# A change to a kernel

A Trainium2 kernel in raw Bass. Each change is traced through the code before it is run; then its result is given, and at the end why.

## The inputs

From the reference program:

~~~python
kernel_name = 'mk_xattn_ffn_d2_seqx_r4_1cfae7'
~~~

The reference program's inputs, by name, type and shape:

~~~text
x: float32 [4, 512, 512]
ctx_1024: float32 [4, 512, 256]
L0_xattn_Wq: float32 [128, 256]
L0_xattn_bq: float32 [128]
L0_xattn_Wk: float32 [128, 256]
L0_xattn_bk: float32 [128]
L0_ffn_w_router: float32 [512]
L0_ffn_wq: float32 [512, 2048]
L0_ffn_bq: float32 [2048]
L0_ffn_wk: float32 [512, 1024]
L0_ffn_bk: float32 [1024]
L0_ffn_wv: float32 [512, 1024]
L0_ffn_bv: float32 [1024]
L0_ffn_wo: float32 [2048, 512]
L0_ffn_w_gate: float32 [512, 2048]
L0_ffn_w_up: float32 [512, 2048]
L0_ffn_w_down: float32 [2048, 512]
L0_ffn_ln1_w: float32 [512]
L0_ffn_ln2_w: float32 [512]
L1_xattn_Wq: float32 [512, 512]
L1_xattn_bq: float32 [512]
L1_xattn_Wk: float32 [256, 512]
L1_xattn_bk: float32 [512]
L1_xattn_Wv: float32 [256, 512]
L1_xattn_bv: float32 [512]
L1_xattn_Wkv_dca: float32 [256, 1024]
L1_xattn_bkv_dca: float32 [1024]
L1_xattn_qn_w: float32 [32]
L1_xattn_qn_b: float32 [32]
L1_xattn_kn_w: float32 [32]
L1_xattn_kn_b: float32 [32]
L1_xattn_kn_dca_w: float32 [32]
L1_xattn_kn_dca_b: float32 [32]
L1_xattn_Wo: float32 [512, 512]
L1_xattn_bo: float32 [512]
L1_ffn_gate_w: float32 [512, 32]
L1_ffn_w_gate: float32 [32, 512, 352]
L1_ffn_w_up: float32 [32, 512, 352]
L1_ffn_w_down: float32 [32, 352, 512]
L1_ffn_sw_gate: float32 [512, 704]
L1_ffn_sw_up: float32 [512, 704]
L1_ffn_sw_down: float32 [704, 512]
~~~

## The kernel

This version passes the check below. Parts that the changes do not touch are left out, as marked.

~~~python
from contextlib import ExitStack
import numpy as np
import concourse.bass as bass
from concourse import mybir
F32 = mybir.dt.float32
F32R = mybir.dt.float32r
I32 = mybir.dt.int32
U32 = mybir.dt.uint32
ALU = mybir.AluOpType
ACT = mybir.ActivationFunctionType
AX = mybir.AxisListType
P = 128
B, S, D = 4, 512, 512
TOK = B * S
NT = TOK // P
# ... lines 16 to 23 left out
def sems(nc, c, prefix, names):
    made = [nc.alloc_semaphore(prefix + n) for n in names.split()]
    c.of_stage += made
    return made
# ... lines 28 to 43 left out
def load_constants(nc, c):
    with ExitStack() as stack:
        ctx_rows = sbuf(nc, stack, "ctx_rows", [P, 2, JT, CTX])
        const_loaded, ctx_even, ctx_odd, turned, copied = sems(
# ... lines 48 to 77 left out
def map_attention(nc, c):
    with ExitStack() as stack:
# ... lines 80 to 93 left out
        w_loaded, w_turned, w_copied = sems(nc, c, "a_", "w_loaded w_turned w_copied")
        x_loaded = sems(nc, c, "a_", " ".join(f"x_loaded{b}" for b in range(B)))
        var_ready, rstd_ready, xln_ready, xln_turned, xlnT_ready = sems(
            nc, c, "a_", "var_ready rstd_ready xln_ready xln_turned xlnT_ready")
        qk_ready, qkT_ready, energy_ready, max_ready, exp_ready, prob_ready = sems(
            nc, c, "a_", "qk_ready qkT_ready energy_ready max_ready exp_ready prob_ready")
        prob_turned, attT_ready, mixed, added, dve_chain = sems(
# ... lines 101 to 274 left out
def token_choice_ffn(nc, c):
# ... lines 276 to 284 left out
    with ExitStack() as kept:
# ... lines 286 to 294 left out
        heads_loaded, = sems(nc, c, "b_", "heads_loaded")
        with ExitStack() as stack:
            hs = sbuf(nc, stack, "b_hs", [P, NT, D])
# ... lines 298 to 315 left out
            router_loaded, loaded, var_ready, rstd_ready, score_ready, score_turned, score_T_ready, score_stored, scores_spread = sems(
                nc, c, "b_", "router_loaded loaded var_ready rstd_ready score_ready score_turned score_T_ready score_stored scores_spread")
            chosen_ready, slot_counted, hot_ready, gathered, hot_turned, chain_dve, gate_ready, gate_exp = sems(
# ... lines 319 to 340 left out
            def _(dve):
# ... lines 342 to 345 left out
                with dve.Fori(0, B) as b:
                    tiles = [bass.ds(b * JT + j, 1) for j in range(JT)]
                    for t in tiles:
                        last = nc.vector.tensor_scalar(hs[:, t, :], c.X[:, t, :], mv[:, t, 0:1], rstd[:, t],
# ... lines 350 to 352 left out
                    for j, t in enumerate(tiles):
                        last = nc.vector.scalar_tensor_tensor(c.bank[4 + j][:].unsqueeze(1), hs[:, t, :], 1.0,
# ... lines 355 to 360 left out
                with dve.Fori(0, B) as b:
                    for j in range(JT):
                        t = bass.ds(b * JT + j, 1)
                        nc.vector.tensor_tensor(c.X[:, t, :], c.X[:, t, :], hs[:, t, :], ALU.add)
# ... lines 365 to 423 left out
            def _(pe):
# ... lines 425 to 431 left out
                for g in range(GROUPS):
                    for n in range(per):
                        t = g * per + n
                        nc.tensor.matmul(c.bank[g][:], slot_hot[:, t, :], hs[:, t, :], start=(n == 0), stop=(n == per - 1))
# ... lines 436 to 447 left out
        def rms_turned(stack, pre, row, sq, which):
            ms = sbuf(nc, stack, pre + "ms", [P, GROUPS])
            squared, ms_ready, r_ready, row_ready, turned, hT_ready, chained = sems(
# ... lines 451 to 477 left out
        with ExitStack() as stack:
# ... lines 479 to 491 left out
            wo_even, wo_odd, bias_loaded, projected, biased_ready, qk_ready, qk_turned, qkT_ready = sems(
                nc, c, "b_", "wo_even wo_odd bias_loaded projected biased_ready qk_ready qk_turned qkT_ready")
            scored, max_ready, exp_ready, prob_ready, prob_turned, probT_ready, valued, oT_ready, out_ready, added = sems(
                nc, c, "b_", "scored max_ready exp_ready prob_ready prob_turned probT_ready valued oT_ready out_ready added")
            wo_loaded = [wo_even, wo_odd]
            turn_ready, masked, inverted = sems(nc, c, "b_", "turn_ready masked inverted")
# ... lines 498 to 651 left out
        with ExitStack() as stack:
# ... lines 653 to 659 left out
            part_loaded = sems(nc, c, "b_", " ".join(f"part{n}_loaded" for n in range(PARTS)))
            gated, upped, silu_ready, mid_ready, mid_turned, midT_ready, out_ready = sems(
                nc, c, "b_", "gated upped silu_ready mid_ready mid_turned midT_ready mlp_ready")
            chain_dve, diff_ready, spread, landed = sems(nc, c, "b_", "chain3 diff_ready spread landed")
# ... lines 664 to 677 left out
            def _(dve):
# ... lines 679 to 694 left out
                for t in range(NT):
                    dve.wait_ge(spread, t + 1)
                    nc.vector.tensor_tensor(c.X[:, t, :], c.X[:, t, :], c.bank[t % 8][:], ALU.add).then_inc(landed, 1)
                    if t > 0:
                        row_stats(nc, dve, c, t - 1, landed, t)
                row_stats(nc, dve, c, NT - 1, landed, NT)
# ... lines 701 to 713 left out
            def _(pe):
# ... lines 715 to 747 left out
                for t in range(NT):
                    if t >= 8:
                        pe.wait_ge(landed, t - 7)
# ... lines 751 to 755 left out
def project_heads(nc, c):
# ... lines 757 to 759 left out
    with ExitStack() as stack:
# ... lines 761 to 781 left out
        q_loaded, loaded, kv_loaded, affine_loaded, var_ready, rstd_ready, rows_ready, rows_turned, rowsT_ready, ctx_ready = sems(
            nc, c, "x_", "q_loaded loaded kv_loaded affine_loaded var_ready rstd_ready rows_ready rows_turned rowsT_ready ctx_ready")
        q_weights_ready, kv_weights_ready, q_done, kv_done, q_copied, k_copied, hvar_ready, hrstd_ready, squared, dve_chain = sems(
            nc, c, "x_", "q_weights_ready kv_weights_ready q_done kv_done q_copied k_copied hvar_ready hrstd_ready squared dve_chain")
        q_scaled, k_scaled, zeroed, stored_even, stored_odd = sems(
# ... lines 787 to 963 left out
def context_attention(nc, c):
# ... lines 965 to 972 left out
    with ExitStack() as stack:
# ... lines 974 to 992 left out
        const_loaded, w_loaded, zeros_set, zeros_stored, sel_ready, blank_set = sems(
            nc, c, "y_", "const_loaded w_loaded zeros_set zeros_stored sel_ready blank_set")
        rows_even, rows_odd, v_even, v_odd = sems(nc, c, "y_", "rows_even rows_odd v_even v_odd")
        q_turned, k_turned, q_high, k_high, q_exact, k_exact, q_low, k_low = sems(
            nc, c, "y_", "q_turned k_turned q_high k_high q_exact k_exact q_low k_low")
        scored, max_ready, nmax_turned, nmaxT_ready, shifted, exp_ready, added_two, added_three = sems(
            nc, c, "y_", "scored max_ready nmax_turned nmaxT_ready shifted exp_ready added_two added_three")
        summed, sums_ready, inverted, scales_ready, main_valued, last_valued, main_scaled, last_scaled = sems(
            nc, c, "y_", "summed sums_ready inverted scales_ready main_valued last_valued main_scaled last_scaled")
        mixed, out_ready, added = sems(nc, c, "y_", "mixed out_ready added")
# ... lines 1003 to 1312 left out
TOPK = 6
# ... lines 1314 to 1316 left out
ROUTED_TILES = TOK * TOPK // P + E_
ROUTED_END = NT + ROUTED_TILES
TILES = ROUTED_END + NT
def route_tokens(nc, c, hs, slots, weights, tile_set, tiles_through):
    with ExitStack() as stack:
# ... lines 1322 to 1339 left out
        hot = sbuf(nc, stack, "r_hot", [P, TOPK, NT, E_])
# ... lines 1341 to 1344 left out
        slotsf = sbuf(nc, stack, "r_slotsf", [P, NT, TOPK])
# ... lines 1346 to 1353 left out
        loaded, var_ready, rstd_ready, rows_ready, rows_turned, rowsT_ready, gated, taken = sems(
            nc, c, "r_", "loaded var_ready rstd_ready rows_ready rows_turned rowsT_ready gated taken")
        exped, members_ready, counted, expert_ready, expert_turned, dve_chain, hs_stored, exp_ready, ones_set, hs_ready = sems(
# ... lines 1357 to 1359 left out
        def _(sp):
# ... lines 1361 to 1364 left out
            sp.dma_start(c.dram["d_hs"].rearrange("(t p) d -> p t d", p=P), hs[:]).then_inc(hs_stored, 16)
# ... lines 1366 to 1372 left out
        def _(dve):
# ... lines 1374 to 1376 left out
            with dve.Fori(0, B) as b:
# ... lines 1378 to 1382 left out
                for j in range(JT):
                    t = bass.ds(b * JT + j, 1)
                    last = nc.vector.tensor_scalar(hs[:, t, :], c.X[:, t, :], mv[:, t, 0:1], rstd[:, t],
# ... lines 1386 to 1415 left out
            link(nc.vector.reduce_sum(wsum[:], top[:, :, 0:TOPK], AX.X))
            link(nc.vector.reciprocal(wsum[:], wsum[:]))
            nc.vector.tensor_tensor(weights[:], top[:, :, 0:TOPK], wsum[:].unsqueeze(2).broadcast_to((P, NT, TOPK)), ALU.mult)
            wide = (P, NT, E_)
            for k in range(TOPK):
                last = nc.vector.tensor_tensor(hot[:, k], iota[:, 0:E_].unsqueeze(1).broadcast_to(wide),
                                               indexf[:, :, k:k + 1].broadcast_to(wide), ALU.is_equal)
            link(last)
            link(nc.vector.tensor_tensor(member[:], hot[:, 0], hot[:, 1], ALU.add))
            for k in range(2, TOPK):
                link(nc.vector.tensor_tensor(member[:], member[:], hot[:, k], ALU.add))
            link(nc.vector.memset(members_before[:, 0, :], 0.0))
            for t in range(1, NT):
                link(nc.vector.tensor_tensor(members_before[:, t, :], members_before[:, t - 1, :], member[:, t - 1, :], ALU.add))
            nc.vector.tensor_tensor(small[:], members_before[:, NT - 1, :], member[:, NT - 1, :], ALU.add).then_inc(members_ready, 1)
            dve.wait_ge(counted, 1)
            nc.vector.tensor_copy(place[:].rearrange("p t e -> p (t e)"), c.bank[5])
            link(nc.vector.tensor_copy(count[:], c.bank[6][:, 0:E_]))
            link(nc.vector.tensor_tensor(over[:], count[:].unsqueeze(2).broadcast_to((P, E_, NT)),
                                         steps[:].unsqueeze(1).broadcast_to((P, E_, NT)), ALU.is_gt))
            link(nc.vector.reduce_sum(tiles[:], over[:], AX.X))
            link(nc.vector.tensor_scalar(tiles[:], tiles[:], 1.0, None, ALU.max))
            link(nc.vector.tensor_tensor_scan(through[:], ones[:, 0:E_], tiles[:], 0.0, ALU.mult, ALU.add))
            link(nc.vector.tensor_tensor(first_slot[:], through[:], tiles[:], ALU.subtract))
            link(nc.vector.tensor_scalar(first_slot[:], first_slot[:], float(P), None, ALU.mult))
            link(nc.vector.tensor_scalar(small[:], through[:], part[:, 0:1], None, ALU.is_le, ALU.add, accum_out=expert_of[:]))
            nc.vector.tensor_scalar(expert_of[:], expert_of[:], float(E_ - 1), 1.0, ALU.min, ALU.add).then_inc(expert_ready, 1)
            link(nc.vector.tensor_tensor(place[:], place[:], first_slot[:].unsqueeze(1).broadcast_to(wide), ALU.add))
            for k in range(TOPK):
                link(nc.vector.tensor_tensor(work[:], hot[:, k], place[:], ALU.mult))
                link(nc.vector.reduce_sum(slotsf[:, :, k], work[:], AX.X))
            nc.vector.tensor_copy(slots[:], slotsf[:])
            nc.vector.tensor_scalar(tiles_through[:, 1:1 + E_], through[0:1, :], float(NT), None, ALU.add)
            nc.vector.memset(tiles_through[:, 0:1], NT)
            nc.vector.memset(tile_set[:, 0:NT], 0)
            nc.vector.memset(tile_set[:, ROUTED_END:], E_ + 1)
            dve.wait_ge(expert_turned, 1)
            nc.vector.tensor_copy(tile_set[:, NT:ROUTED_END], c.bank[7][0:1, 0:ROUTED_TILES])
        @block.scalar
        def _(act):
            with act.Fori(0, B) as b:
                act.wait_ge(rows_turned, b + 1)
                for k in range(CC):
                    last = nc.scalar.copy(rowsT[:, k, :], c.bank[k])
                last.then_inc(rowsT_ready, 1)
            act.wait_ge(taken, B)
            nc.scalar.activation(score[:], score[:], ACT.Exp).then_inc(exp_ready, 1)
        @block.tensor
        def _(pe):
            pe.wait_ge(loaded, 6 * 16)
            with pe.Fori(0, B) as b:
                pe.wait_ge(rows_ready, b + 1)
                for k in range(CC):
                    for j in range(JT):
                        last = nc.tensor.transpose(c.bank[k][:, j * P:(j + 1) * P], rows[:, j, k * P:(k + 1) * P], c.ident[:])
                last.then_inc(rows_turned, 1)
                pe.wait_ge(rowsT_ready, b + 1)
                for j in range(JT):
                    for k in range(CC):
                        last = nc.tensor.matmul(c.bank[4][:, j * E_:(j + 1) * E_], rowsT[:, k, j * P:(j + 1) * P], w_gate[:, k, :],
                                                start=(k == 0), stop=(k == CC - 1))
                last.then_inc(gated, 1)
            pe.wait_ge(ones_set, 1)
            pe.wait_ge(members_ready, 1)
            nc.tensor.matmul(c.bank[5], tri[:], member[:].rearrange("p t e -> p (t e)"), start=True, stop=False)
            nc.tensor.matmul(c.bank[5], ones[:], members_before[:].rearrange("p t e -> p (t e)"), start=False, stop=True)
            nc.tensor.matmul(c.bank[6][:, 0:E_], ones[:], small[:], start=True, stop=True).then_inc(counted, 1)
            pe.wait_ge(expert_ready, 1)
            nc.tensor.transpose(c.bank[7][0:1, 0:P], expert_of[:], c.ident[:]).then_inc(expert_turned, 1)
def expert_tiles(nc, c, hs, slots, weights, tile_set, tiles_through):
    ME = 3
    cuts = [0, P, 2 * P, M]
    LAST_M = M - 2 * P
    with ExitStack() as stack:
        ones = sbuf(nc, stack, "e_ones", [P, 1])
        gu_in = sbuf(nc, stack, "e_gu_in", [P, CC, 2 * M])
        d_in = sbuf(nc, stack, "e_d_in", [P, ME, D])
        gu_high, gu_low = [sbuf(nc, stack, f"e_gu_{part}", [P, 2, CC, 2 * M], F32R) for part in ("high", "low")]
        d_high, d_low = [sbuf(nc, stack, f"e_d_{part}", [P, 2, ME, D], F32R) for part in ("high", "low")]
        row = [sbuf(nc, stack, f"e_row{n}", [P, D]) for n in range(2)]
        rowT_high = [sbuf(nc, stack, f"e_rowT_high{n}", [P, CC, P], F32R) for n in range(2)]
        rowT_low = [sbuf(nc, stack, f"e_rowT_low{n}", [P, CC, P], F32R) for n in range(2)]
        silu = [sbuf(nc, stack, f"e_silu{n}", [P, M]) for n in range(2)]
        mid = [sbuf(nc, stack, f"e_mid{n}", [P, M]) for n in range(2)]
        midT_high = sbuf(nc, stack, "e_midT_high", [P, ME, P], F32R)
        midT_low = sbuf(nc, stack, "e_midT_low", [P, ME, P], F32R)
        y = [sbuf(nc, stack, f"e_y{n}", [P, D]) for n in range(2)]
        gathered = hs[:, 0:2 * TOPK].rearrange("p (s k) d -> p s k d", s=2)
        LAG = 4
        row_even, row_odd, y_even, y_odd, scattered = sems(nc, c, "e_", "row_even row_odd y_even y_odd scattered")
        gathered_even, gathered_odd, weighed, x_stored, sets_high = sems(
            nc, c, "e_", "gathered_even gathered_odd weighed x_stored sets_high")
        row_loaded, y_stored, gathered_in = [row_even, row_odd], [y_even, y_odd], [gathered_even, gathered_odd]
        gate_loaded, up_loaded, down_loaded, arrivals_seen, ones_set, high_ready, gate_split, up_split, down_split = sems(
            nc, c, "e_", "gate_loaded up_loaded down_loaded arrivals_seen ones_set high_ready gate_split up_split down_split")
        row_turned, rowT_high_ready, rowT_low_ready, gate_done, up_done, silu_ready, mid_ready, mid_turned = sems(
            nc, c, "e_", "row_turned rowT_high_ready rowT_low_ready gate_done up_done silu_ready mid_ready mid_turned")
        midT_high_ready, midT_low_ready, down_done, y_copied = sems(
            nc, c, "e_", "midT_high_ready midT_low_ready down_done y_copied")
        hs_tiles = c.dram["d_hs"].rearrange("(t p) d -> p t d", p=P)
        sorted_tiles = c.dram["d_sorted"].rearrange("(t p) d -> p t d", p=P)
        y_tiles = c.dram["d_y"].rearrange("(t p) d -> p t d", p=P)
        block = stack.enter_context(nc.Block())
        G, U, XT, HT, Y = [c.bank[0], c.bank[1]], [c.bank[2], c.bank[3]], c.bank[4], c.bank[5], [c.bank[6], c.bank[7]]
        @block.sync
        def _(sp):
            def load(n, gate, up, down, again=True):
                if again:
                    sp.wait_ge(gate_split, n)
                sp.dma_start(gu_in[:, :, 0:M], gate.rearrange("(k p) n -> p k n", p=P)).then_inc(gate_loaded, 16)
                if again:
                    sp.wait_ge(up_split, n)
                sp.dma_start(gu_in[:, :, M:2 * M], up.rearrange("(k p) n -> p k n", p=P)).then_inc(up_loaded, 16)
                if again:
                    sp.wait_ge(down_split, n)
                sp.dma_start(d_in[:, 0:2, :], down[0:2 * P, :].rearrange("(k p) n -> p k n", p=P)).then_inc(down_loaded, 16)
                sp.dma_start(d_in[0:LAST_M, 2, :], down[2 * P:M, :]).then_inc(down_loaded, 16)
            def shared(n, half, again=True):
                part = slice(half * M, (half + 1) * M)
                load(n, c.dram["L1_ffn_sw_gate"][:, part], c.dram["L1_ffn_sw_up"][:, part], c.dram["L1_ffn_sw_down"][part, :], again)
            def expert(e):
                load(e + 1, *(c.dram[w][bass.ds(e, 1)].rearrange("a k n -> (a k) n")
                              for w in ("L1_ffn_w_gate", "L1_ffn_w_up", "L1_ffn_w_down")))
            shared(0, 0, again=False)
            for e in range(2):
                expert(e)
            sp.wait_ge(scattered, NT * TOPK * 16)
            for par in range(2):
                sp.wait_ge(row_turned, NT - 1 + par)
                sp.dma_start(row[par][:].unsqueeze(1), sorted_tiles[:, par:par + 1, :]).then_inc(row_loaded[par], 16)
            with sp.Fori(2, E_) as e:
                expert(e)
            shared(E_ + 1, 1)
            for t in range(NT):
                sp.wait_ge(weighed, TOPK * (t + 1))
                sp.dma_start(c.out.rearrange("b (j p) d -> p (b j) d", p=P)[:, t, :], c.X[:, t, :]).then_inc(x_stored, 16)
            sp.wait_ge(x_stored, 16 * NT)
        @block.gpsimd
        def _(pool):
            def arrived(sem, n):
                pool.wait_ge(sem, n)
                pool.nop().then_inc(arrivals_seen, 1)
            def split(n, par):
                done = pool.value_load(tiles_through[0:1, bass.ds(n - 2, 1)], min_val=1, max_val=TILES)
                pool.wait_ge(up_done, done)
                arrived(gate_loaded, 16 * (n + 1))
                nc.gpsimd.tensor_tensor(gu_high[:, par, :, 0:M], gu_in[:, :, 0:M], ones[:].unsqueeze(2).broadcast_to((P, CC, M)), ALU.mult).then_inc(high_ready, 1)
                arrived(up_loaded, 16 * (n + 1))
                nc.gpsimd.tensor_tensor(gu_high[:, par, :, M:2 * M], gu_in[:, :, M:2 * M], ones[:].unsqueeze(2).broadcast_to((P, CC, M)), ALU.mult).then_inc(high_ready, 1)
                pool.wait_ge(high_ready, 3 * (n - 2) + 1)
                nc.gpsimd.tensor_tensor(gu_low[:, par, :, 0:M], gu_in[:, :, 0:M], gu_high[:, par, :, 0:M].bitcast(F32),
                                        ALU.subtract).then_inc(gate_split, 1)
                pool.wait_ge(high_ready, 3 * (n - 2) + 2)
                nc.gpsimd.tensor_tensor(gu_low[:, par, :, M:2 * M], gu_in[:, :, M:2 * M],
                                        gu_high[:, par, :, M:2 * M].bitcast(F32), ALU.subtract).then_inc(up_split, 1)
                pool.wait_ge(down_done, done)
                arrived(down_loaded, 32 * (n + 1))
                nc.gpsimd.tensor_tensor(d_high[:, par, 0:2, :], d_in[:, 0:2, :], ones[:].unsqueeze(2).broadcast_to((P, 2, D)), ALU.mult)
                nc.gpsimd.tensor_tensor(d_high[0:LAST_M, par, 2, :], d_in[0:LAST_M, 2, :], ones[0:LAST_M].broadcast_to((LAST_M, D)), ALU.mult).then_inc(high_ready, 1)
                pool.wait_ge(high_ready, 3 * (n - 2) + 3)
                nc.gpsimd.tensor_tensor(d_low[:, par, 0:2, :], d_in[:, 0:2, :], d_high[:, par, 0:2, :].bitcast(F32), ALU.subtract)
                nc.gpsimd.tensor_tensor(d_low[0:LAST_M, par, 2, :], d_in[0:LAST_M, 2, :],
                                        d_high[0:LAST_M, par, 2, :].bitcast(F32), ALU.subtract).then_inc(down_split, 1)
            nc.gpsimd.memset(ones[:], 1.0).then_inc(ones_set, 1)
            pool.wait_ge(ones_set, 1)
# ... lines 1581 to 1586 stand in the diff
                for par in range(2):
                    split(n * 2 + par, par)
            pool.wait_ge(scattered, NT * TOPK * 16)
            for par in range(2):
                pool.wait_ge(y_stored[par], 16 * (ROUTED_TILES // 2))
            for t in range(NT):
                if t >= 2:
                    pool.wait_ge(weighed, TOPK * (t - 1))
                for k in range(TOPK):
                    nc.gpsimd.indirect_dma_start(gathered[:, t % 2, k, :], None, c.dram["d_y"],
                                                 bass.IndirectOffsetOnAxis(ap=slots[:, t, k:k + 1], axis=0)).then_inc(gathered_in[t % 2], 16)
        def pieces(par):
            return ((gate_loaded, gate_split, 16, [(gu_in[:, :, 0:M], gu_high[:, par, :, 0:M], gu_low[:, par, :, 0:M])]),
                    (up_loaded, up_split, 16, [(gu_in[:, :, M:2 * M], gu_high[:, par, :, M:2 * M], gu_low[:, par, :, M:2 * M])]),
                    (down_loaded, down_split, 32, [(d_in[:, 0:2, :], d_high[:, par, 0:2, :], d_low[:, par, 0:2, :]),
                                                   (d_in[0:LAST_M, 2, :], d_high[0:LAST_M, par, 2, :], d_low[0:LAST_M, par, 2, :])]))
        @block.scalar
        def _(act):
            def load(source, t, par):
                act.dma_start(row[par][:].unsqueeze(1), source[:, bass.ds(t, 1), :]).then_inc(row_loaded[par], 16)
            def copy_row(t, par):
                nc.scalar.copy(row[par][:].unsqueeze(1), hs[:, bass.ds(t, 1), :]).then_inc(row_loaded[par], 16)
            def silus(i, par):
                act.wait_ge(gate_done, i + 1)
                nc.scalar.activation(silu[par][:], G[par][:, 0:M], ACT.Silu).then_inc(silu_ready, 1)
            def copy_rowT(i, par):
                act.wait_ge(row_turned, i + 1)
                nc.scalar.copy(rowT_high[par][:], XT.rearrange("p (k n) -> p k n", k=CC)).then_inc(rowT_high_ready, 1)
            def copy_midT(i):
                act.wait_ge(mid_turned, i + 1)
                nc.scalar.copy(midT_high[:, 0:2, :], HT[:, 0:2 * P].rearrange("p (k n) -> p k n", k=2))
                nc.scalar.copy(midT_high[0:LAST_M, 2, :], HT[0:LAST_M, 2 * P:3 * P]).then_inc(midT_high_ready, 1)
            def store(i, par):
                act.wait_ge(y_copied, i + 1)
                act.dma_start(y_tiles[:, bass.ds(i - NT, 1), :], y[par][:].unsqueeze(1)).then_inc(y_stored[par], 16)
            def steps(i, par, more=True, source=None, t=None, stores=True, old=True, ahead=None):
                silus(i, par)
                if old:
                    copy_midT(i - 1)
                if more:
                    copy_rowT(i + 1, 1 - par)
                if source is not None:
                    load(source, t, 1 - par)
                if ahead is not None:
                    copy_row(ahead, par)
                if stores:
                    store(i - 2, par)
            def high_parts(n):
                for loaded, _, count, tiles in pieces(n):
                    act.wait_ge(loaded, count * (n + 1))
                    for whole, high, _ in tiles:
                        last = nc.scalar.copy(high, whole)
                    last.then_inc(sets_high, 1)
            copy_row(0, 0)
            copy_row(1, 1)
            copy_rowT(0, 0)
            high_parts(0)
            for i in range(2):
                steps(i, i, stores=False, old=(i > 0), ahead=i + 2)
            high_parts(1)
            with act.Fori(1, NT // 2 - 1) as n:
                for par in range(2):
                    steps(n * 2 + par, par, stores=False, ahead=n * 2 + par + 2)
            for i in range(NT - 2, NT + 2):
                if i + 1 < NT:
                    steps(i, i % 2, stores=False)
                else:
                    steps(i, i % 2, source=sorted_tiles, t=i + 3 - NT, stores=False)
            with act.Fori(NT // 2 + 1, ROUTED_END // 2 - 2) as n:
                for par in range(2):
                    steps(n * 2 + par, par, source=sorted_tiles, t=n * 2 + par + 3 - NT)
            for i in range(ROUTED_END - 4, ROUTED_END + 2):
                if i + 3 < ROUTED_END:
                    steps(i, i % 2, source=sorted_tiles, t=i + 3 - NT)
                else:
                    steps(i, i % 2, source=hs_tiles, t=i + 3 - ROUTED_END)
            with act.Fori(ROUTED_END // 2 + 1, TILES // 2 - 2) as n:
                for par in range(2):
                    steps(n * 2 + par, par, source=hs_tiles, t=n * 2 + par + 3 - ROUTED_END, stores=False)
            for i in range(TILES - 4, TILES):
                if i + 3 < TILES:
                    steps(i, i % 2, source=hs_tiles, t=i + 3 - ROUTED_END, stores=False)
                else:
                    steps(i, i % 2, more=(i + 1 < TILES), stores=False)
            copy_midT(TILES - 1)
        @block.vector
        def _(dve):
# ... lines 1674 to 1696 left out
            def weigh(t, par, first, last):
                if first == 0:
                    dve.wait_ge(y_copied, ROUTED_END + t + 1)
                    dve.wait_ge(gathered_in[par], TOPK * 16 * ((t - par) // 2 + 1))
                x = c.X[:, bass.ds(t, 1), :]
                for k in range(first, last):
                    if k > 0:
                        dve.wait_ge(weighed, t * TOPK + k)
# ... lines 1705 to 1712 left out
            def steps(i, par, more=True, weighs=None):
# ... lines 1714 to 1716 left out
                if weighs is not None:
                    weigh(weighs, par, 0, TOPK // 2)
                multiply(i, par)
                if weighs is not None:
                    weigh(weighs, par, TOPK // 2, TOPK)
# ... lines 1722 to 1759 left out
            for t in range(NT - LAG, NT):
                weigh(t, t % 2, 0, TOPK)
# ... lines 1762 to 1834 left out
def routed_ffn(nc, c):
    with ExitStack() as stack:
        slots = sbuf(nc, stack, "f_slots", [P, NT, TOPK], U32)
        weights = sbuf(nc, stack, "f_weights", [P, NT, TOPK])
        tile_set = sbuf(nc, stack, "f_tile_set", [1, TILES], I32)
        tiles_through = sbuf(nc, stack, "f_tiles_through", [1, 1 + E_], I32)
        hs = sbuf(nc, stack, "f_hs", [P, NT, D])
        route_tokens(nc, c, hs, slots, weights, tile_set, tiles_through)
        expert_tiles(nc, c, hs, slots, weights, tile_set, tiles_through)
def build(nc, aps, out):
# ... lines 1845 to 1848 left out
    with ExitStack() as stack:
# ... lines 1850 to 1856 left out
        half_set, = sems(nc, c, "g_", "half_set")
# ... lines 1858 to 1911 left out
~~~

## The check

Each version is built for the chip and then run in the instruction-level simulator with its race detector on. The run must end, and the outputs must be finite and agree with the reference within bounds. A version can fail by a data race, a semaphore race, a deadlock, NaN or inf, wrong values, a read of memory that it has not written, or a refusal by the build. The simulator fills memory that was never written with NaN and refuses most reads of bytes that still belong to an earlier tile.

## Change 1, to the kernel above

~~~diff
--- before.py
+++ after.py
@@ -1581,6 +1581,8 @@
             pool.wait_ge(y_copied, 6)
             for t in range(NT):
                 for k in range(TOPK):
+                    if t * TOPK + k >= 2:
+                        pool.wait_ge(scattered, 16 * (t * TOPK + k - 1))
                     nc.gpsimd.indirect_dma_start(c.dram["d_sorted"], bass.IndirectOffsetOnAxis(ap=slots[:, t, k:k + 1], axis=0),
                                                  hs[:, t, :], None).then_inc(scattered, 16)
             with pool.Fori(1, E_ // 2 + 1) as n:
~~~

### Trace

1. The single hunk is in the gpsimd block, inside `for t in range(NT)` / `for k in range(TOPK)`. It adds `if t * TOPK + k >= 2: pool.wait_ge(scattered, 16 * (t * TOPK + k - 1))` ahead of each scatter. It touches the semaphore `scattered` and the issue timing of the scatters that read `hs` and `slots` and write `d_sorted`. No buffer, bank, shape or operand changes.

2. Constants: TOK = 2048, NT = 16, TOPK = 6, so there are 96 scatters. Call i = t * 6 + k. The indices i = 0 and 1 have no wait. Index i = 2 waits for 16, i = 3 for 32, i = 48 for 752, and i = 95 for 1504. Every one is positive and a multiple of 16.

3. Can a wait ask for more than has been issued? Before scatter i, exactly i scatters are issued on the pool queue, worth 16 * i in the end. The wait asks for 16 * (i - 1), which is always 16 less. At i = 2 the supply is 32 against a need of 16; at i = 95 it is 1520 against 1504. No scatter depends on a later pool instruction, so the new waits cannot hang by themselves.

4. Does the delay starve another engine into a cycle? Sync waits `scattered` for `NT * TOPK * 16` = 1536 before the two loads from `sorted_tiles`. It has already issued `shared(0, 0)` and its two `expert(e)` calls, whose waits are on the splits. The `n = 0` splits are not made by the pool loop, which starts at `pool.Fori(1, ...)`; they belong to the vector block, whose lines are partly left out. Scatters need the earlier `pool.wait_ge(y_copied, 6)` and their own completions; the wait on `ones_set` ahead of them is met by the pool queue's own memset. That closes the cycle question on the printed lines: the scatters drain, 1536 arrives, and both waiters proceed.

5. Which increments can meet each new wait? At i = 2, scatters 0 and 1 are both in flight, each with `.then_inc(scattered, 16)`. Nothing waits between them. The Trainium skill's DMA page states that with SWDGE all 16 engines each post a +1, that engines finish independently, and that two in-flight DMAs sharing a semaphore let early completions of the later one fill the count of the earlier. So 16 can be reached by 16 from scatter 0, by 16 from scatter 1, or by a mix such as 9 + 7.

6. Does the issue order on the pool queue close that? The same page says that two DMAs through one engine are not ordered in their writes and that nothing orders DMAs across the 16 engines. Issue order is therefore no completion order, and the question stays open against the code.

7. A middle trip: before i = 48, the preceding wait (i = 47) was for 736 = 46 * 16, with 47 issued. The new wait is for 752 with 48 issued (768). At least 736 has arrived, yet 32 units beyond that are outstanding among scatters at and around 46 and 47, and the threshold lies halfway through them. The same ambiguity holds at i = 95: 1504 of 1520. Every one of the 94 added waits is of this kind.

8. How do the surrounding waits on DMA semaphores stand? The full wait `NT * TOPK * 16` admits only one set of increments, all 96. `down_loaded` takes two transfers of 16 and is waited at `32 * (n + 1)`, with the next load held by `down_split`. `gathered_in[t % 2]` is split by parity and the following gathers of that parity wait on `weighed`, so its threshold `TOPK * 16 * (...)` equals all that has been issued. The rows use `row_even` and `row_odd`. These thresholds coincide with everything issued on their semaphore; the added one does not.

9. Does the ambiguous wait spoil data? The scatters read `hs[:, t, :]`, which the new wait does not protect, and write rows of `d_sorted`, whose readers still require 1536. Nothing consumes bytes on the strength of a partial count. The values would be right on any order, so no data race, NaN or wrong value follows from it.

10. Weighing: space, operands and progress are unaffected, and final consumers keep their full count. The remaining fault is that a wait on `scattered` can be met by different increments of two unordered transfers. It arises first at i = 2 and on every schedule where scatters 0 and 1 overlap, which the code always permits. The race detector is expected to report it as a semaphore race there; the doubt left is whether it treats transfers of one pool queue as ordered.

Verdict before the run: it fails with a semaphore race (chance of passing: 13 in 100).

### Result

The version failed with a semaphore race.

~~~text
SemaphoreRace: Pool (I-7384) waits for semaphore $122 e_scattered >= 16, which can be met by Pool (I-7378) (incremented it to 16) and also by Pool (I-7381) (incremented it to 32): on hardware the wait may pass after either.
~~~

## Trying a fix

Steps 5 and 7 found this fault. The first added wait, at i = 2, asks `e_scattered` for 16 while I-7378 and I-7381, which fit scatters 0 and 1, are both outstanding and unordered. A repair needs each threshold to equal everything issued, with two scatters still allowed in flight.

~~~diff
--- before.py
+++ after.py
@@ -1582,6 +1582,6 @@
             for t in range(NT):
                 for k in range(TOPK):
-                    if t * TOPK + k >= 2:
-                        pool.wait_ge(scattered, 16 * (t * TOPK + k - 1))
+                    if k % 2 == 0 and t * TOPK + k >= 2:
+                        pool.wait_ge(scattered, 16 * (t * TOPK + k))
                     nc.gpsimd.indirect_dma_start(c.dram["d_sorted"], bass.IndirectOffsetOnAxis(ap=slots[:, t, k:k + 1], axis=0),
                                                  hs[:, t, :], None).then_inc(scattered, 16)
~~~

TOPK is 6, so an even k means an even call i. Before it, i scatters are issued and the wait asks for 16 * i, which all of them must supply; later increments are ordered after the wait. At most two scatters fly, no semaphore is added, and the 1536 waits stay valid. The 47 waits, from 32 to 1504, cannot exceed their supply. The remaining risk is a second fault that the first one hid, which the printed lines do not suggest. Chance of passing: 95 in 100.

The patched version passed the check.

The run confirms that the check accepts 47 waits, each for everything issued so far. It does not compare pacings, and the patched version was not run on a chip. The patch cures the ambiguity and keeps a bound of two scatters, but adds more order than needed: an even call also waits for the call just before it, so that overlap between pairs is given up. The waits for 1536 needed no mending.

## Why change 1 failed

Where DMAs share a semaphore and the waiting queue does not already know the count it asks for, an increment that the wait did not count is safe only when it is ordered after the wait or after the increments that were counted. At the first added wait, the second scatter's increment is ordered after neither. The Trainium skill's DMA page gives the reason: a partial count of a shared semaphore does not name a transfer. Before the change, these lines were protected because the waits on `scattered` asked for the total of all the scatters.

On a chip the early pass would harm no data: the partial wait guards neither `hs` nor `d_sorted`, and every printed wait ahead of the `d_sorted` loads still needs 1536. Only the pacing of issue would be loose (not run).

The trace in hindsight. Steps 5 and 6 decided it. The result settles step 10's doubt for this wait: the checker does not treat the increments of scatters 0 and 1, two transfers of the pool queue, as ordered. Recounted and correct: 94 added waits, 736 and 752 at indices 47 and 48, 1504 of 1520 at index 95.

Step 4 has one false attribution, "they belong to the vector block". The printed scalar block makes the high halves of sets 0 and 1 with `high_parts(0)` and `high_parts(1)`; who makes their low halves stands in left-out lines. The step's conclusion does not depend on it, since the added waits need only earlier scatters.

To carry over. When a change adds a wait to pace DMAs that share a semaphore, compare each threshold with everything issued on that semaphore so far. If it is less than that total but more than the queue already knows to have landed, and the outstanding transfers are unordered, the wait is ambiguous. Waiting for the whole total once per group makes the two numbers equal, and so does one semaphore per in-flight slot, which keeps more overlap.
